# A change to a kernel

A Trainium2 kernel in raw Bass. Each change is traced through the code before it is run; then its result is given, and at the end why.

## The inputs

From the reference program:

~~~python
kernel_name = 'mk_xattn_ffn_d1_seqx_r8_a23d23'
~~~

The reference program's inputs, by name, type and shape:

~~~text
x: float32 [32, 64, 128]
ctx_1024: float32 [32, 64, 128]
fside_BxSx3_0: float32 [32, 64, 3]
L0_xattn_Wq: float32 [128, 128]
L0_xattn_bq: float32 [128]
L0_xattn_Wk: float32 [128, 128]
L0_xattn_bk: float32 [128]
L0_xattn_Wv: float32 [128, 128]
L0_xattn_bv: float32 [128]
L0_xattn_Wo: float32 [128, 128]
L0_xattn_bo: float32 [128]
L0_xattn_dist_emb: float32 [33, 16]
L0_ffn_gate_wi: float32 [128, 512]
L0_ffn_gate_bi: float32 [512]
L0_ffn_gate_wo: float32 [512, 128]
L0_ffn_gate_bo: float32 [128]
L0_ffn_exp_wi: float32 [8, 128, 512]
L0_ffn_exp_bi: float32 [8, 512]
L0_ffn_exp_wo: float32 [8, 512, 128]
L0_ffn_exp_bo: float32 [8, 128]
~~~

## The kernel

This version passes the check below. Parts that the changes do not touch are left out, as marked.

~~~python
from contextlib import ExitStack
import numpy as np
import concourse.bass as bass
from concourse import mybir
F32 = mybir.dt.float32
BF16 = mybir.dt.bfloat16
I32 = mybir.dt.int32
U32 = mybir.dt.uint32
ALU = mybir.AluOpType
ACT = mybir.ActivationFunctionType
AX = mybir.AxisListType
P = 128
SELU_ALPHA = 1.6732632423543772
SELU_SCALE = 1.0507009873554805
EPS = 1e-5
TWO_ONES = float(np.array([0x3F803F80], np.uint32).view(np.float32)[0])
MAX_DIST = 5.0
CAND = 32
CAP = 128
def build(nc, x, ctx_in, pos, Wq, bq, Wk, bk, Wv, bv, Wo, bo, emb, g_wi, g_bi, g_wo, g_bo, e_wi, e_bi, e_wo, e_bo, out):
    B, L, D = x.shape
    BINS1, H = emb.shape
    NB = BINS1 - 1
    HD = D // H
    T = B * L // P
    F = g_wi.shape[1]
    FC = F // P
    E = e_wi.shape[0]
    NG = 4
    TG = T // NG
    GTOK = TG * P
    BG = GTOK // L
    JB = P // NB
    IB = L // JB
    HP = H // 2
    JH = 8
    KBUF = 3
    RG = H // JH
    RP = JH * HD
    VW = 2 * HD + 2
    SC = HD ** -0.5
    SLOTS = E * CAP
    NC = T * CAND // P
    MEMB = 3 * E
    LABELS_AT = 4 * E
    XWW = LABELS_AT + 2
    CW = XWW - MEMB
    EB = 2
    NB2 = E // EB
    MAXRI = T * CAND // CAP
    assert (L, D, NB, HD, P // CAND, CAP) == (64, P, 32, 8, TG, P) and MAXRI == P // CAND
    FAR = 4.0 * B * L
    st = ExitStack()
    with st:
        def dram(name, shape, dt):
            return nc.dram_tensor(name, shape, dt, kind="Internal").ap()
        def sb(name, shape, dt, where=st):
            return where.enter_context(nc.sbuf_tensor(name, shape, dt))
        def sem(name):
            return st.enter_context(nc.semaphore(name))
        x2_dram = dram("x2_dram", [B * L, D], F32)
        bins_dram = dram("bins_dram", [T, JB, IB, 2, L], BF16)
        X = sb("X", [P, T, D], F32)
# ... lines 64 to 84 left out
        XW = sb("XW", [P, T, XWW], BF16)
# ... lines 86 to 96 left out
        CX = XN2
        XCT = early[:, 0:4 * GTOK].rearrange("p (a n) -> p a n", a=4)
        XN = early[:, 4 * GTOK:6 * GTOK].rearrange("p (a t d) -> p a t d", a=2, t=TG)
        XT, CT = XCT[:, 0:2, :], XCT[:, 2:4, :]
# ... lines 101 to 103 left out
        KT = sb("KT", [P, KBUF, GTOK], F32, ab)
        KD = sb("KD", [P, KBUF, JH, GTOK], F32, ab)
        QT = sb("QT", [P, NG, GTOK], F32, ab)
        VD = sb("VD", [P, B, HP, VW], F32, ab)
        BB = sb("BB", [P, 4, IB * P], BF16, ab)
        OH = sb("OH", [P, 2, IB * P], BF16, ab)
# ... lines 110 to 120 left out
        BD = sb("BD", [P, 3, H, JB], BF16, ab)
        PR = sb("PR", [P, 2, H, L], F32, ab)
        PT = sb("PT", [P, 2, HP, P], F32, ab)
        mx = sb("mx", [P, 2, H], F32, ab)
        rsum = sb("rsum", [P, H], F32, ab)
        AO = sb("AO", [P, 2, D], F32, ab)
        AOT = sb("AOT", [P, 2, P], F32, ab)
# ... lines 128 to 139 left out
        XC = sb("XC", [P, NC, MEMB], BF16)
        OC = sb("OC", [P, NC, D], F32)
        G2 = sb("G2", [P, NC, SLOTS], BF16)
        SG = sb("SG", [P, 2, FC, GTOK], F32)
        GE = sb("GE", [P, 2, GTOK], F32)
        GR = sb("GR", [P, 2, GTOK], F32)
        LG = sb("LG", [P, TG, D], F32)
# ... lines 147 to 162 left out
        XR = sb("XR", [P, E, D], F32)
        XG = sb("XG", [P, SLOTS], F32)
        he = sb("he", [P, 2, FC, CAP], F32)
        hr = sb("hr", [P, 2, FC, CAP], F32)
        SE = sb("SE", [P, E, FC, CAP], F32)
        eb_exp = sb("eb_exp", [P, E, FC], F32)
        eb_lin = sb("eb_lin", [P, E, FC], F32)
        memc = sb("memc", [P, NC, CW], BF16)
        wsl = sb("wsl", [P, E], F32)
        ebo_rows = sb("ebo_rows", [P, E, D], F32)
        row_i = sb("row_i", [P, E], I32)
        Yr = sb("Yr", [P, 2, 2, D], F32)
        Y3 = sb("Y3", [P, 3, E, D], BF16)
        pair = [st.enter_context(nc.psum_tensor(f"pair{i}", [P, 1024], F32)) for i in range(4)]
        bank = [pair[i // 2][:, 512 * (i % 2):512 * (i % 2) + 512] for i in range(8)]
        SPS = [bank[0], bank[1], bank[2], bank[3]]
        PTP = [bank[4], bank[5]]
        OPS, MPS = bank[6], bank[7]
        YB = [OPS, MPS, PTP[1], OPS]
        NY = len(YB)
        SCB = [PTP[0], SPS[0]]
        BKB = [SPS[1], SPS[2], SPS[3], SPS[0]]
        XRB = [SPS[2], SPS[3], MPS, MPS] + [PTP[0]] * (E // 2)
        RB = [OPS, MPS]
        LG2 = [[OPS, MPS]] * (NG - 1)
        LGB = [PTP[0], PTP[1], SPS[0], SPS[1]]
        KB, QB = [SPS[0], SPS[1], SPS[0], SPS[1]], [SPS[2], SPS[3], SPS[2], OPS]
        CTP, XTP = (0, 1, 0, 0), (1, 1, 0, 1)
        d_posq, oh_done, posq_tr, posq_done, bias_tr, perm_done, s_first, s_mm, pool_c, d_out, pool_seen = map(sem, (
            "d_posq", "oh_done", "posq_tr", "posq_done", "bias_tr", "perm_done", "s_first", "s_mm", "pool_c", "d_out", "pool_seen"))
        d_rows, xr_tr = map(sem, ("d_rows", "xr_tr"))
        d_xr = [sem(f"d_xr{e}") for e in range(E)]
        stats_ready, d_small, xn_done, d_wk, d_wv, d_wq, d_tab = map(sem, (
            "stats_ready", "d_small", "xn_done", "d_wk", "d_wv", "d_wq", "d_tab"))
        ct_tr, k_mm, v_mm, ct_ev, k_ev, v_ev, xt_tr, q_mm = map(sem, (
            "ct_tr", "k_mm", "v_mm", "ct_ev", "k_ev", "v_ev", "xt_tr", "q_mm"))
        xt_ev, q_ev, ge_done, d_gate, d_eb, d_ebi, d_ew, ao_tr, wo_mm = map(sem, (
            "xt_ev", "q_ev", "ge_done", "d_gate", "d_eb", "d_ebi", "d_ew", "ao_tr", "wo_mm"))
        aot_ev, sub_done, exp_done, pv_mm, p_tr, pt_ev, n2_tr, n2_ev = map(sem, (
            "aot_ev", "sub_done", "exp_done", "pv_mm", "p_tr", "pt_ev", "n2_tr", "n2_ev"))
        consts2, h_mm, sg_done, cnt_done, xc_mm, xc_ev = map(sem, (
            "consts2", "h_mm", "sg_done", "cnt_done", "xc_mm", "xc_ev"))
        xg_ev, eh_mm, se_done, he_done, dve_c = map(sem, (
            "xg_ev", "eh_mm", "se_done", "he_done", "dve_c"))
        x2_done, mv2_done, n2_done, ao_done, lg_mm, lg_ev, rank_mm = map(sem, (
            "x2_done", "mv2_done", "n2_done", "ao_done", "lg_mm", "lg_ev", "rank_mm"))
        cnt_half, dve_outer, g1_done, slot_mm, dve_inner, g2_done, ws_mm, wsl_done = map(sem, (
            "cnt_half", "dve_outer", "g1_done", "slot_mm", "dve_inner", "g2_done", "ws_mm", "wsl_done"))
        hr_done, y_mm, yb_done, y3_done, sc_mm, eb_mm, eb_row, rows_done = map(sem, (
            "hr_done", "y_mm", "yb_done", "y3_done", "sc_mm", "eb_mm", "eb_row", "rows_done"))
        g1_tr, g2_tr, gt2_ev, y0_done, yr_done, gt1_ev, back_mm, sum_mm = map(sem, (
            "g1_tr", "g2_tr", "gt2_ev", "y0_done", "yr_done", "gt1_ev", "back_mm", "sum_mm"))
        oc_done = [sem(f"oc_done{half}") for half in range(2)]
        x_back = [sem(f"x_back{q}") for q in range(NC)]
        mem_mm, mem_ev, g1_zero, vs_done, cnt_mm, i8_done, chosen = map(sem, (
            "mem_mm", "mem_ev", "g1_zero", "vs_done", "cnt_mm", "i8_done", "chosen"))
        w3_done, f_done, gb_mm, gb_ready, rsum_done, stats_done, rstd_done = map(sem, (
            "w3_done", "f_done", "gb_mm", "gb_ready", "rsum_done", "stats_done", "rstd_done"))
        var2_done, shift_done, pool_const, dve_const, d_late = map(sem, (
            "var2_done", "shift_done", "pool_const", "dve_const", "d_late"))
        WARM, IDENT, PART, KEYS, VD_ONES, NOUGHT, CONSTS, EBO_ZERO, LABELS = range(1, 10)
        VD_ZERO, BIASES, WQ_SCALED, BD_READY = 1, 2, 3, 3 + JB
        sq_done, root_done, bins_done = map(sem, ("sq_done", "root_done", "bins_done"))
        df_done, d2_done = ([sem(f"{name}_{who}") for who in ("dve", "pool")] for name in ("df_done", "d2_done"))
        by_maker = lambda sems, g: (sems[0], 1) if g == 0 else (sems[1], g)
        d_pos, d_binw = ([sem(f"{name}{g}") for g in range(NG)] for name in ("d_pos", "d_binw"))
        d_cx = [sem(f"d_cx{g}") for g in range(NG)]
        d_x = [sem(f"d_x{g}") for g in range(NG)]
        d_bb = [sem(f"d_bb{i}") for i in range(4)]
        d_kd = [sem(f"d_kd{g}") for g in range(NG)]
        d_zero = [sem(f"d_zero{a}") for a in range(1, KBUF)]
        def chain(eng, s, first=0):
            n = [0]
            def link(ins):
                n[0] += 1
                ins.then_inc(s, 1)
                eng.wait_ge(s, first + n[0])
            return link, n
        xt_dram = x.rearrange("b l d -> (b l) d").rearrange("(t p) d -> p t d", p=P)
        cx_dram = ctx_in.rearrange("b l d -> (b l) d").rearrange("(t p) d -> p t d", p=P)
        out_rows = out.rearrange("b l d -> (b l) d")
        out_dram = out_rows.rearrange("(t p) d -> p t d", p=P)
        col = lambda v: v.rearrange("(p a) -> p a", a=1)
        pos_dram = pos.rearrange("b l c -> (b l) c").rearrange("(t p) c -> p t c", p=P)
        row = lambda v: v.rearrange("(a n) -> a n", a=1)
        tiles = lambda g: slice(TG * g, TG * (g + 1))
        by_head = lambda a: a.rearrange("p (r j d) -> p r j d", r=RG, j=JH)
        by_turns = lambda a: a.rearrange("p (r d j) -> p r j d", r=RG, j=JH)
        nought = x2r[:, :, :].rearrange("p t d -> p (t d)")
        def store_bins(eng, g):
            eng.wait_ge(bins_done, g + 1)
            for b2 in range(2):
                eng.dma_start(bins_dram[tiles(g), :, :, b2, :].rearrange("t j i m -> (j i) t m"), binv[b2 * L:(b2 + 1) * L, tiles(g), :]
                              ).then_inc(d_binw[g], 16)
        block = st.enter_context(nc.Block())
        @block.sync
        def _(sp):
            def load_x(g):
                sp.dma_start(X[:, tiles(g), :], xt_dram[:, tiles(g), :]).then_inc(d_x[g], 16)
            def load_cx(g):
                sp.dma_start(CX[:, tiles(g), :], cx_dram[:, tiles(g), :]).then_inc(d_cx[g], 16)
            def load_pos(g):
                for b2 in range(2):
                    src = pos.rearrange("(t b) k c -> b t (k c)", b=2)[b2:b2 + 1, tiles(g)]
                    sp.dma_start(posk[b2 * L:(b2 + 1) * L, tiles(g)].rearrange("p t k c -> p t (k c)"),
                                 src.broadcast_to([L, TG, L * 3])).then_inc(d_pos[g], 16)
            def spread_bins(t):
                if t % TG == 0:
                    sp.wait_ge(d_binw[t // TG], 32)
                if t >= 4:
                    sp.wait_ge(oh_done, t - 3)
                sp.dma_start(BB[:, t % 4, :], bins_dram[t].rearrange("j i b m -> j (i b m)").unsqueeze(0).broadcast_to([NB, JB, IB * P])
                             ).then_inc(d_bb[t % 4], 16)
            def zero_keys(a):
                sp.wait_ge(pool_const, NOUGHT)
                sp.dma_start(KD[:, a], nought.unsqueeze(1).broadcast_to([P, JH, GTOK])).then_inc(d_zero[a - 1], 16)
            def spread_keys(g):
                sp.wait_ge(k_ev, g + 1)
                if g == 0:
                    sp.wait_ge(pool_const, KEYS)
                elif g < KBUF:
                    sp.wait_ge(d_zero[g - 1], 16)
                else:
                    sp.wait_ge(s_mm, TG * (g - KBUF + 1))
                for j in range(JH):
                    sp.dma_start(KD[j::JH, g % KBUF, j, :], KT[j::JH, g % KBUF, :]).then_inc(d_kd[g], 16)
            def load_expert(e):
                sp.dma_start(w_ei[:, e, :], e_wi[e]).then_inc(d_ew, 16)
                sp.dma_start(w_eo[:, e, :, :], e_wo[e].rearrange("(c p) h -> p c h", p=P)).then_inc(d_ew, 16)
# ... lines 292 to 346 left out
        def _(pool):
            link, _n = chain(pool, pool_c)
            def inverse_std(g):
                nc.gpsimd.tensor_tensor(rstd[:, tiles(g)], vare[:, tiles(g)], half_neg[:, :], ALU.pow).then_inc(rstd_done, 1)
            def differences(g):
                ts = tiles(g)
                pool.wait_ge(d_pos[g], 32)
                nc.gpsimd.tensor_tensor(df[:, ts], posq[:, ts, :].unsqueeze(2).broadcast_to([P, TG, L, 3]), posk[:, ts], ALU.subtract).then_inc(df_done[1], 1)
            def distances(g):
                ts = tiles(g)
                pool.wait_ge(sq_done, g + 1)
                link(nc.gpsimd.tensor_tensor(d2[:, ts], df[:, ts, :, 0], df[:, ts, :, 1], ALU.add))
                link(nc.gpsimd.tensor_tensor(d2[:, ts], d2[:, ts], df[:, ts, :, 2], ALU.add))
                nc.gpsimd.tensor_scalar(d2[:, ts], d2[:, ts], 1e-30, 1e30, ALU.max, ALU.min).then_inc(d2_done[1], 1)
# ... lines 361 to 416 left out
            nc.gpsimd.memset(G1[:, :, :].rearrange("p t n -> p (t n)").bitcast(F32), 0.0).then_inc(g1_zero, 1)
            def choose_ahead(g):
                ts = tiles(g)
                pool.wait_ge(i8_done, g + 1)
                link(nc.gpsimd.tensor_copy(i2f[:, ts, :], i8[:, ts, 0:2]))
                for k_ in range(2):
                    last = nc.gpsimd.tensor_tensor(eq[:, k_, ts], i2f[:, ts, k_:k_ + 1].broadcast_to([P, TG, E]),
                                                   exp_iota[:, :].unsqueeze(1).broadcast_to([P, TG, E]), ALU.subtract)
                link(last)
                link(nc.gpsimd.tensor_tensor(eq[:, :, ts], eq[:, :, ts], eq[:, :, ts], ALU.mult))
                link(nc.gpsimd.tensor_scalar(eq[:, :, ts], eq[:, :, ts], 1.0, -1.0, ALU.min, ALU.mult))
                link(nc.gpsimd.tensor_scalar(eq[:, :, ts], eq[:, :, ts], 1.0, None, ALU.add))
                link(nc.gpsimd.tensor_tensor(XW[:, ts, MEMB:LABELS_AT], eq[:, 0, ts], eq[:, 1, ts], ALU.add))
                link(nc.gpsimd.tensor_scalar(hit[:, 0:2, :].rearrange("p k t -> p t k"), i2f[:, ts, :], -1.0, float(E), ALU.mult, ALU.add))
                link(nc.gpsimd.tensor_scalar(hit[:, 0:2, :], hit[:, 0:2, :], 0.0, 1.0, ALU.max, ALU.min))
                link(nc.gpsimd.tensor_tensor(hit[:, 2, :], hit[:, 0, :], hit[:, 1, :], ALU.add))
                nc.gpsimd.tensor_scalar(Ub[:, ts], hit[:, 2, :], 1.0, None, ALU.min).then_inc(chosen, 1)
                pool.wait_ge(chosen, g + 1)
            def weights(ts):
                n = ts.stop - ts.start
                link(nc.gpsimd.tensor_tensor(w2[:, ts, :], v8[:, ts, 0:2], vs[:, ts].unsqueeze(2).broadcast_to([P, n, 2]), ALU.mult))
                for k_ in range(2):
                    last = nc.gpsimd.tensor_tensor(we[:, k_, ts], eq[:, k_, ts], w2[:, ts, k_:k_ + 1].broadcast_to([P, n, E]), ALU.mult)
                link(last)
                link(nc.gpsimd.tensor_tensor(Wt[:, ts, :], we[:, 0, ts], we[:, 1, ts], ALU.add))
                w3 = [XW[:, ts, s_ * E:(s_ + 1) * E] for s_ in range(3)]
                link(nc.gpsimd.tensor_copy(w3[0], Wt[:, ts, :]))
                link(nc.gpsimd.tensor_tensor(Wr[:, ts, :], Wt[:, ts, :], w3[0], ALU.subtract))
                link(nc.gpsimd.tensor_copy(w3[1], Wr[:, ts, :]))
                nc.gpsimd.tensor_tensor(w3[2], Wr[:, ts, :], w3[1], ALU.subtract).then_inc(w3_done, 1)
            for g in range(NG - 1):
                choose_ahead(g)
                if g < 2:
                    pool.wait_ge(vs_done, g + 1)
                    weights(tiles(g))
            pool.wait_ge(f_done, 1)
            pool.wait_ge(vs_done, 3)
            weights(slice(2 * TG, T))
            pool.wait_ge(d_rows, 16 * NG)
            pool.wait_ge(cnt_done, 1)
            rounds = pool.value_load(cnt_i[0:1, 0:1], min_val=1, max_val=MAXRI)
            with pool.Fori(0, rounds) as ro:
                with pool.Fori(ro * rounds, ro * rounds + rounds) as k:
                    for e in range(E):
                        pool.wait_ge(rows_done, k * E + e + 1)
                        pool.sem_inc(pool_seen, 1)
                        pool.indirect_dma_start(XR[:, e, :], None, x2_dram, bass.IndirectOffsetOnAxis(row_i[:, e:e + 1], 0),
                                                bounds_check=B * L - 1).then_inc(d_xr[e], 16)
        @block.scalar
        def _(act):
            act.dma_start(CX[:, tiles(0), :], cx_dram[:, tiles(0), :]).then_inc(d_cx[0], 16)
            act.dma_start(w_att[:, 1, :], Wk).then_inc(d_wk, 16)
            act.dma_start(CX[:, tiles(1), :], cx_dram[:, tiles(1), :]).then_inc(d_cx[1], 16)
            act.dma_start(w_att[:, 0, :], Wq).then_inc(d_wq, 16)
            act.dma_start(w_att[:, 2, :], Wv).then_inc(d_wv, 16)
            act.wait_ge(pool_const, WARM)
            nc.scalar.activation(junk[:, :], lnalpha[:, :], ACT.Sqrt)
            def evac_ct(g):
                act.wait_ge(ct_tr, g + 1)
                if g >= 2:
                    act.wait_ge(k_mm, g - 1)
                    act.wait_ge(v_mm, g - 1)
                nc.scalar.activation(CT[:, g % 2, :].rearrange("p (b i j) -> p b i j", b=BG, j=JB),
                                     PTP[CTP[g]][:, :].rearrange("p (b j i) -> p b i j", b=BG, j=JB), ACT.Copy).then_inc(ct_ev, 1)
            def evac_k(g):
                act.wait_ge(k_mm, g + 1)
                if g >= KBUF:
                    act.wait_ge(d_kd[g - KBUF], 16 * JH)
                nc.scalar.activation(KT[:, g % KBUF, :], KB[g][:, :], ACT.Identity, bias=bcols[:, 1:2]).then_inc(k_ev, 1)
            def values(g):
                act.wait_ge(v_mm, g + 1)
                for h2 in range(2):
                    q = slice(h2 * L, (h2 + 1) * L)
                    nc.scalar.activation(VD[q, BG * g:BG * (g + 1), :, h2 * HD:(h2 + 1) * HD],
                                         (OPS, MPS)[g % 2][q, :].rearrange("p (b c d) -> p b c d", b=BG, c=HP), ACT.Copy).then_inc(v_ev, 1)
            def evac_xt(g):
                act.wait_ge(xt_tr, g + 1)
                if g >= 2:
                    act.wait_ge(q_mm, g - 1)
                nc.scalar.activation(XT[:, g % 2, :], PTP[XTP[g]][:, :], ACT.Copy).then_inc(xt_ev, 1)
            def evac_q(g):
                act.wait_ge(q_mm, g + 1)
                nc.scalar.activation(QT[:, g, :], QB[g][:, :], ACT.Identity, bias=bcols[:, 3:4]).then_inc(q_ev, 1)
            def square(g):
                act.wait_ge(*by_maker(df_done, g))
                nc.scalar.activation(df[:, tiles(g)], df[:, tiles(g)], ACT.Square).then_inc(sq_done, 1)
            def root(g):
                act.wait_ge(*by_maker(d2_done, g))
                nc.scalar.activation(dv[:, tiles(g)], d2[:, tiles(g)], ACT.Sqrt).then_inc(root_done, 1)
            act.wait_ge(d_wk, 16)
            nc.scalar.activation(by_turns(w_k[:, :]), by_head(w_att[:, 1, :]), ACT.Copy).then_inc(perm_done, 1)
            evac_ct(0)
            act.wait_ge(d_small, 48)
            for i in range(2):
                last = nc.scalar.activation(by_turns(brow[:, 3 + i, :]), by_head(brow[:, i, :]), ACT.Copy)
            last.then_inc(perm_done, 1)
            evac_ct(1)
# ... lines 514 to 541 left out
            def aot(t):
                act.wait_ge(ao_tr, t + 1)
                if t == 0:
                    act.wait_ge(d_late, 32)
                if t >= 2:
                    act.wait_ge(wo_mm, t - 1)
                nc.scalar.activation(AOT[:, t % 2, :], MPS[:, 0:P], ACT.Identity, bias=bcols[:, 2:3]).then_inc(aot_ev, 1)
            def norm2(g):
                act.wait_ge(shift_done, g + 1)
                for t in range(TG * g, TG * g + TG):
                    last = nc.scalar.activation(XN2[:, t, :], X[:, t, :], ACT.Identity, scale=rstd[:, t:t + 1], bias=shift[:, t:t + 1])
                last.then_inc(n2_done, 1)
            def evac_n2(g):
                act.wait_ge(n2_tr, g + 1)
                if g == 0:
                    act.wait_ge(s_mm, T)
                nc.scalar.activation(XN2T[:, GTOK * g:GTOK * (g + 1)], PTP[g % 2][:, :], ACT.Copy).then_inc(n2_ev, 1)
# ... lines 559 to 591 left out
            def bias_rows(i):
                act.wait_ge(eb_mm, i + 1)
                nc.scalar.activation(ebo_rows[0:1, 4 * i:4 * i + 4, :].rearrange("a e h -> a (e h)"), SPS[2 + i][0:1, :], ACT.Copy).then_inc(eb_row, 1)
# ... lines 595 to 597 left out
            def experts(k):
                def turn_candidates(half):
                    act.wait_ge(g1_tr, k * 2 + half + 1)
                    nc.scalar.activation(GT1[:, half * (T // 2):(half + 1) * (T // 2), :].rearrange("p t n -> p (t n)"),
                                         PTP[half][:, :].bitcast(BF16), ACT.Copy).then_inc(gt1_ev, 1)
                def turn_back(b):
                    act.wait_ge(g2_tr, k * NB2 + b + 1)
                    nc.scalar.activation(GT2[:, :, EB * b:EB * b + EB, :], PTP[b % 2][:, :].bitcast(BF16).rearrange("p (q e n) -> p q e n", q=NC, e=EB),
                                         ACT.Copy).then_inc(gt2_ev, 1)
                def weigh(i):
                    if i == 0:
                        act.wait_ge(wsl_done, k + 1)
                    act.wait_ge(y_mm, k * NY + i + 1)
                    for j in range(2):
                        e = 2 * i + j
                        last = nc.scalar.activation(Y3[:, 0, e, :], YB[i][:, j * D:(j + 1) * D], ACT.Identity, scale=wsl[:, e:e + 1])
                    last.then_inc(y0_done, 1)
                turn_candidates(0)
                turn_candidates(1)
# ... lines 617 to 620 left out
                for e in range(E):
# ... lines 622 to 632 left out
                    if e % 2 == 1 and e >= 3:
                        weigh((e - 3) // 2)
                weigh(NY - 1)
            act.wait_ge(cnt_done, 1)
            rounds = act.value_load(cnt_i[0:1, 0:1], min_val=1, max_val=MAXRI)
# ... lines 638 to 641 left out
        def _(dve):
            link, _n = chain(dve, dve_c)
            def statistics(g):
                dve.wait_ge(d_x[g], 16)
                for t in range(TG * g, TG * g + TG):
                    last = nc.vector.bn_stats(stats[:, t, :], X[:, t, :])
                link(last)
                for t in range(TG * g, TG * g + TG):
                    last = nc.vector.bn_aggr(mv[:, t, :], stats[:, t, :])
                link(last)
                nc.vector.tensor_scalar(vare[:, tiles(g)], mv[:, tiles(g), 1], EPS, None, ALU.add).then_inc(stats_ready, 1)
            def normalise(g):
                dve.wait_ge(rstd_done, g + 1)
                if g >= 2:
                    dve.wait_ge(xt_tr, g - 1)
                for t in range(TG * g, TG * g + TG):
                    last = nc.vector.tensor_scalar(XN[:, g % 2, t % TG, :], X[:, t, :], mv[:, t, 0:1], rstd[:, t:t + 1], ALU.subtract, ALU.mult)
                last.then_inc(xn_done, 1)
            def negative_bins(g):
                ts = tiles(g)
                dve.wait_ge(root_done, g + 1)
                link(nc.vector.tensor_scalar(dv[:, ts], dv[:, ts], NB / MAX_DIST, 2.0 ** 23, ALU.mult, ALU.add))
                link(nc.vector.tensor_scalar(rt[:, ts], dv[:, ts], -2.0 ** 23, None, ALU.add))
                link(nc.vector.scalar_tensor_tensor(out=sm[:, ts], in0=rt[:, ts], scalar=(MAX_DIST / NB) ** 2, in1=rt[:, ts], op0=ALU.mult, op1=ALU.mult))
                link(nc.vector.tensor_tensor(near[:, ts], sm[:, ts], d2[:, ts], ALU.is_gt))
                nc.vector.tensor_tensor(binv[:, ts, :], near[:, ts], rt[:, ts], ALU.subtract).then_inc(bins_done, 1)
            def shifts2(g):
                dve.wait_ge(rstd_done, NG + g + 1)
                nc.vector.scalar_tensor_tensor(out=shift[:, tiles(g)], in0=mv[:, tiles(g), 0], scalar=-1.0, in1=rstd[:, tiles(g)], op0=ALU.mult, op1=ALU.mult).then_inc(shift_done, 1)
            def one_hot(t):
                dve.wait_ge(d_bb[t % 4], 16 * (t // 4 + 1))
                if t >= 2:
                    dve.wait_ge(s_mm, t - 1)
                nc.vector.tensor_scalar(OH[:, t % 2, :], BB[:, t % 4, :], bin_id[:, 0:1], None, ALU.is_equal).then_inc(oh_done, 1)
            def add_bo(g):
                if g == 0:
                    dve.wait_ge(d_late, 32)
                link(nc.vector.tensor_tensor(X[:, tiles(g), :], X[:, tiles(g), :], bo_b[:, :].unsqueeze(1).broadcast_to([P, TG, D]), ALU.add))
# ... lines 680 to 710 left out
            dve.wait_ge(d_pos[0], 32)
            nc.vector.tensor_tensor(df[:, first], posq[:, first, :].unsqueeze(2).broadcast_to([P, TG, L, 3]), posk[:, first], ALU.subtract).then_inc(df_done[0], 1)
            dve.wait_ge(bias_tr, 1)
            link(nc.vector.tensor_copy(bcols[:, 1:3], OPS[:, 1:3]))
# ... lines 715 to 735 left out
            dve.wait_ge(d_tab, 32)
            link(nc.vector.tensor_tensor(tab[:, :], tab[:, :], tab_last[:, :], ALU.subtract))
            link(nc.vector.tensor_copy(tab_h[:, 0], tab[:, :]))
            link(nc.vector.tensor_tensor(tab_r[:, :], tab[:, :], tab_h[:, 0], ALU.subtract))
            link(nc.vector.tensor_copy(tab_h[:, 1], tab_r[:, :]))
            link(nc.vector.tensor_tensor(tab_h[:, 2], tab_r[:, :], tab_h[:, 1], ALU.subtract))
            for j in range(JB):
                nc.vector.tensor_scalar(BD[:, :, :, j], tab_h[:, :, :], jmask[:, j:j + 1], None, ALU.mult).then_inc(dve_const, 1)
# ... lines 744 to 746 left out
            for t in range(T):
# ... lines 748 to 752 left out
                nc.vector.tensor_tensor(PR[:, t % 2].rearrange("p h (i k) -> p h i k", i=2), rows,
                                        mx[:, t % 2].unsqueeze(2).unsqueeze(3).broadcast_to([P, H, 2, L // 2]), ALU.subtract).then_inc(sub_done, 1)
                if t + 2 < T:
                    one_hot(t + 2)
                if t >= 1:
                    after_attention(t - 2 if t >= 2 else None, t - 1)
                if t + 1 < NG:
                    negative_bins(t + 1)
# ... lines 761 to 771 left out
            def gate_logits(g, us, n, o):
                dve.wait_ge(lg_mm, n)
                nc.vector.tensor_tensor(LG[:, us, :], o[:, :].rearrange("p (t h) -> p t h", t=TG)[:, us, :],
                                        gbo_b[:, :].unsqueeze(1).broadcast_to([P, us.stop - us.start, D]), ALU.add).then_inc(lg_ev, 1)
                dve.wait_ge(lg_ev, n)
            def top(g, us):
                for u in range(us.start, us.stop):
                    last = nc.vector.max(v8[:, TG * g + u, :], LG[:, u, :])
                link(last)
                for u in range(us.start, us.stop):
                    last = nc.vector.max_index(i8[:, TG * g + u, :], v8[:, TG * g + u, :], LG[:, u, :])
                return last
            def shares(ts):
                link(nc.vector.tensor_tensor(vs[:, ts], v8[:, ts, 0], v8[:, ts, 1], ALU.add))
                nc.vector.reciprocal(vs[:, ts], vs[:, ts]).then_inc(vs_done, 1)
            def choose_last():
                ts = tiles(NG - 1)
                link(nc.vector.tensor_copy(i2f[:, ts, :], i8[:, ts, 0:2]))
                for k_ in range(2):
                    last = nc.vector.tensor_tensor(eq[:, k_, ts], i2f[:, ts, k_:k_ + 1].broadcast_to([P, TG, E]),
                                                   exp_iota[:, :].unsqueeze(1).broadcast_to([P, TG, E]), ALU.is_equal)
                link(last)
                link(nc.vector.tensor_tensor(XW[:, ts, MEMB:LABELS_AT], eq[:, 0, ts], eq[:, 1, ts], ALU.add))
                nc.vector.reduce_max(Ub[:, ts], XW[:, ts, MEMB:LABELS_AT], AX.X).then_inc(f_done, 1)
            for g in range(NG):
                for c in range(FC):
# ... lines 798 to 805 left out
                    if g >= 1 and c in (1, FC - 1):
                        half = c // 2
                        us = slice(2 * half, 2 * half + 2)
                        gate_logits(g - 1, us, 2 * (g - 1) + half + 1, LG2[g - 1][half])
                        last = top(g - 1, us)
# ... lines 811 to 814 left out
                if g == 0:
# ... lines 816 to 819 left out
                    for t in range(T - TG, T):
                        last = nc.vector.tensor_scalar(XN2[:, t, :], X[:, t, :], mv[:, t, 0:1], rstd[:, t:t + 1], ALU.subtract, ALU.mult)
                    last.then_inc(n2_done, 1)
                    dve.wait_ge(d_ebi, 16)
# ... lines 824 to 828 left out
            for u in range(TG):
                one = slice(u, u + 1)
                gate_logits(NG - 1, one, 2 * (NG - 1) + u + 1, LGB[u])
                last = top(NG - 1, one)
            link(last)
            choose_last()
            shares(slice(2 * TG, T))
            dve.wait_ge(rank_mm, 1)
            link(nc.vector.scalar_tensor_tensor(out=rank[:, :], in0=Ub[:, :], scalar=-FAR, in1=MPS[:, 0:T], op0=ALU.mult, op1=ALU.add))
            def pick_candidates():
                for j in range(TG):
                    last = nc.vector.tensor_tensor(G1[:, j::TG, j * CAND:(j + 1) * CAND],
                                                   rank[:, j::TG].unsqueeze(2).broadcast_to([P, NC, CAND]),
                                                   slot_iota[:, 0:CAND].unsqueeze(1).broadcast_to([P, NC, CAND]), ALU.is_equal)
                last.then_inc(g1_done, 1)
            def count_rounds():
                dve.wait_ge(cnt_mm, 1)
                link(nc.vector.reduce_max(cnt[:, :], PTP[0][:, 0:2 * T], AX.X))
                link(nc.vector.tensor_scalar(cnt[:, :], cnt[:, :], float(CAP - 1), float(CAP), ALU.add, ALU.max))
                link(nc.vector.tensor_scalar(cnt_i[:, :], cnt[:, :], float(MAXRI * CAP), None, ALU.min))
                nc.vector.tensor_scalar(cnt_i[:, :], cnt_i[:, :], CAP.bit_length() - 1, None, ALU.logical_shift_right).then_inc(cnt_done, 1)
            def members_out(done):
                dve.wait_ge(mem_mm, done)
                nc.vector.tensor_copy(memc[:, :, :], OPS[:, 0:NC * CW].rearrange("p (q w) -> p q w", w=CW)).then_inc(mem_ev, 1)
            dve.wait_ge(g1_zero, 1)
            pick_candidates()
            count_rounds()
            members_out(1)
            dve.wait_ge(cnt_done, 1)
            rounds = dve.value_load(cnt_i[0:1, 0:1], min_val=1, max_val=MAXRI)
            ISTEPS = 2
            def experts(k):
                ilink, inn = chain(dve, dve_inner, k * ISTEPS)
                def pick_slots(e):
                    nc.vector.tensor_tensor(G2[:, :, e * CAP:(e + 1) * CAP], slot[:, :, e:e + 1].broadcast_to([P, NC, CAP]),
                                            slot_iota[:, :].unsqueeze(1).broadcast_to([P, NC, CAP]), ALU.is_equal).then_inc(g2_done, 1)
                def row_of_slots(e):
                    dve.wait_ge(sum_mm, k * E + e + 1)
                    nc.vector.tensor_copy(row_i[:, e:e + 1], RB[e % 2][:, e:e + 1]).then_inc(rows_done, 1)
                def evac_xg(e):
                    dve.wait_ge(xr_tr, k * E + e + 1)
                    nc.vector.tensor_copy(XG[:, e * CAP:(e + 1) * CAP], XRB[e][:, 0:CAP]).then_inc(xg_ev, 1)
                def selu(e):
                    dve.wait_ge(he_done, k * E + e + 1)
                    for c in range(FC // 2, FC):
                        last = nc.vector.tensor_scalar(hr[:, e % 2, c, :], bank[e % 4][:, c * CAP:(c + 1) * CAP],
                                                       eb_lin[:, e, c:c + 1], -SELU_ALPHA, ALU.add, ALU.max)
                    last.then_inc(hr_done, 1)
                    dve.wait_ge(hr_done, k * E + e + 1)
                    nc.vector.scalar_tensor_tensor(out=SE[:, e], in0=he[:, e % 2], scalar=SELU_ALPHA, in1=hr[:, e % 2],
                                                   op0=ALU.min, op1=ALU.add).then_inc(se_done, 1)
                def weigh_rest(i):
                    dve.wait_ge(y0_done, k * NY + i + 1)
                    for j in range(2):
                        e = 2 * i + j
                        last = nc.vector.scalar_tensor_tensor(out=Yr[:, i % 2, j], in0=YB[i][:, j * D:(j + 1) * D], scalar=wsl[:, e:e + 1],
                                                              in1=Y3[:, 0, e, :], op0=ALU.mult, op1=ALU.subtract)
                    last.then_inc(yr_done, 1)
                    dve.wait_ge(yr_done, k * NY + i + 1)
                    es = slice(2 * i, 2 * i + 2)
                    nc.vector.tensor_copy(Y3[:, 1, es], Yr[:, i % 2]).then_inc(yb_done, 1)
                    dve.wait_ge(yb_done, k * NY + i + 1)
                    nc.vector.tensor_tensor(Y3[:, 2, es], Yr[:, i % 2], Y3[:, 1, es], ALU.subtract).then_inc(y3_done, 1)
                pick_slots(0)
                row_of_slots(0)
                pick_slots(1)
                for e in range(2, E - 1):
                    pick_slots(e)
                    row_of_slots(e - 1)
                evac_xg(0)
                pick_slots(E - 1)
                row_of_slots(E - 2)
                row_of_slots(E - 1)
                dve.wait_ge(g2_done, k * E + E)
                ilink(nc.vector.tensor_scalar(slot[:, :, :], slot[:, :, :], -float(CAP), None, ALU.add))
                evac_xg(1)
                evac_xg(2)
                dve.wait_ge(ws_mm, k + 1)
                ilink(nc.vector.reduce_sum(wsl[:, :], OPS[:, 0:3 * E].rearrange("p (e s) -> p e s", s=3), AX.X))
                nc.vector.tensor_scalar(wsl[:, :], wsl[:, :], SELU_SCALE, None, ALU.mult).then_inc(wsl_done, 1)
                selu(0)
                evac_xg(3)
                for e in range(1, E):
                    if e >= 3 and e + 1 < E:
                        evac_xg(e + 1)
                    selu(e)
                    if e == 1:
                        dve.wait_ge(wsl_done, k + 1)
                    if e % 2 == 1 and e >= 3:
                        weigh_rest((e - 3) // 2)
                assert inn[0] == ISTEPS, inn
                weigh_rest(NY - 1)
                for half in range(2):
                    qs = slice(2 * half, 2 * half + 2)
                    dve.wait_ge(sc_mm, k * 2 + half + 1)
                    nc.vector.tensor_tensor(OC[:, qs, :], OC[:, qs, :], SCB[half][:, :].rearrange("p (q h) -> p q h", q=NC)[:, qs, :], ALU.add).then_inc(oc_done[half], 1)
                    dve.wait_ge(oc_done[half], k + 1)
            def back(ro):
                for q in range(NC):
                    dve.wait_ge(back_mm, ro * NC + q + 1)
                    nc.vector.tensor_tensor(X[:, tiles(q), :], X[:, tiles(q), :], BKB[q][:, :].rearrange("p (t h) -> p t h", t=TG), ALU.add).then_inc(x_back[q], 1)
            with dve.Fori(0, rounds) as ro:
                olink, on = chain(dve, dve_outer, ro * 3)
                dve.wait_ge(slot_mm, ro + 1)
                olink(nc.vector.scalar_tensor_tensor(out=slot[:, :, :], in0=memc[:, :, 0:E], scalar=-FAR,
                                                     in1=MPS[:, 0:NC * E].rearrange("p (q e) -> p q e", e=E), op0=ALU.mult, op1=ALU.add))
                with dve.Fori(ro * rounds, ro * rounds + rounds) as k:
                    experts(k)
                back(ro)
                for q in range(NC):
# ... lines 939 to 946 left out
        def _(pe):
            mm, tr = nc.tensor.matmul, nc.tensor.transpose
            def ctx_transposes(g):
                pe.wait_ge(d_cx[g], 16)
                if g >= 2:
                    pe.wait_ge(ct_ev, g - 1 if g == 2 else g)
                for u in range(TG):
                    last = tr(PTP[CTP[g]][:, u * P:(u + 1) * P], CX[:, TG * g + u, :], ident[:, :])
                last.then_inc(ct_tr, 1)
            def project_k(g):
                pe.wait_ge(ct_ev, g + 1)
                if g >= 2:
                    pe.wait_ge(k_ev, g - 1)
                mm(KB[g][:, :], w_k[:, :], CT[:, g % 2, :], start=True, stop=True).then_inc(k_mm, 1)
# ... lines 961 to 973 left out
            def x_transposes(g):
                pe.wait_ge(xn_done, g + 1)
                if g in (0, 2):
                    pe.wait_ge(ct_ev, (2, 0, NG)[g])
                else:
                    pe.wait_ge(xt_ev, g // 2 + 1)
                for u in range(TG):
                    last = tr(PTP[XTP[g]][:, u * P:(u + 1) * P], XN[:, g % 2, u, :], ident[:, :])
                last.then_inc(xt_tr, 1)
            def project_q(g):
                pe.wait_ge(xt_ev, g + 1)
                if g == 2:
                    pe.wait_ge(q_ev, 1)
                if g == 3:
                    pe.wait_ge(v_ev, 2 * NG)
                mm(QB[g][:, :], w_q[:, :], XT[:, g % 2, :], start=True, stop=True).then_inc(q_mm, 1)
# ... lines 990 to 1019 left out
            def biases(t):
# ... lines 1021 to 1023 left out
                if t < 2:
                    pe.wait_ge((k_ev, q_ev)[t], NG - t)
                else:
                    pe.wait_ge(sub_done, t - 1)
                pe.wait_ge(oh_done, t + 1)
# ... lines 1029 to 1033 left out
            def scores(t, turn):
# ... lines 1035 to 1040 left out
                for r in range(RG):
                    ih, rows = (r + turn) % 2, slice(r * RP, (r + 1) * RP)
                    for b2 in range(2):
                        q0 = (t % TG) * P + b2 * L
# ... lines 1045 to 1047 left out
            def p_transposes(t):
                pe.wait_ge(exp_done, t + 1)
                for half in range(2):
                    if t >= 1:
                        pe.wait_ge(pt_ev, 2 * (t - 1) + half + 1)
                    else:
                        pe.wait_ge(xt_ev, NG)
                    for c in range(4):
                        cc = 4 * half + c
                        last = tr(PTP[half][:, c * P:(c + 1) * P], PR[:, t % 2, 2 * cc:2 * cc + 2, :].rearrange("p h k -> p (h k)"), ident[:, :])
                    last.then_inc(p_tr, 1)
            def p_v(t):
                if t >= 1:
                    pe.wait_ge(ao_done, t)
                else:
                    pe.wait_ge(q_ev, NG)
                for c in range(HP):
                    if c % 4 == 0:
                        pe.wait_ge(pt_ev, 2 * t + c // 4 + 1)
                    for b2 in range(2):
                        last = mm(OPS[b2 * L:(b2 + 1) * L, c * VW:(c + 1) * VW], PT[:, t % 2, c, b2 * L:(b2 + 1) * L],
                                  VD[:, 2 * t + b2, c, :], start=True, stop=True)
                last.then_inc(pv_mm, 1)
            def ao_transpose(t):
                pe.wait_ge(ao_done, t + 1)
                if t >= 1:
                    pe.wait_ge(x2_done, t)
                tr(MPS[:, 0:P], AO[:, t % 2, :], ident[:, :]).then_inc(ao_tr, 1)
            def out_project(t):
                pe.wait_ge(aot_ev, t + 1)
                if t == 0:
                    pe.wait_ge(d_late, 32)
                mm(MPS[:, P:2 * P], AOT[:, t % 2, :], w_att[:, 3, :], start=True, stop=True).then_inc(wo_mm, 1)
# ... lines 1081 to 1088 left out
            def n2_transposes(g):
                pe.wait_ge(n2_done, g + 1)
                if g >= 2:
                    pe.wait_ge(n2_ev, g - 1)
                else:
                    pe.wait_ge(pt_ev, 2 * (T - 1 + g) - 1 + g)
                for u in range(TG):
                    last = tr(PTP[g % 2][:, u * P:(u + 1) * P], XN2[:, TG * g + u, :], ident[:, :])
                last.then_inc(n2_tr, 1)
            def hidden(g, c):
                n = FC * g + c
                if n == 0:
                    pe.wait_ge(d_gate, 64)
                if n in (0, 2):
                    pe.wait_ge(sub_done, T - 1 + n // 2)
                if c == 0:
                    pe.wait_ge(n2_ev, g + 1)
                if n >= 4:
                    pe.wait_ge(sg_done, n - 3)
                mm(SPS[n % 4][:, :], w_gi[:, c * P:(c + 1) * P], XN2T[:, GTOK * g:GTOK * (g + 1)], start=True, stop=True).then_inc(h_mm, 1)
# ... lines 1109 to 1127 left out
            def gate_correction():
                for c in range(FC):
                    last = mm(OPS[:, 0:D], neg_alpha[:, :], w_go[:, c, :], start=(c == 0), stop=(c == FC - 1))
                last.then_inc(gb_mm, 1)
            def expert_correction(i, c):
                if i == 0 and c == 0:
                    pe.wait_ge(d_ew, 16 * 2 * E)
                last = mm(SPS[2 + i][0:1, :], neg_alpha[:, 0:1], w_eo[:, 4 * i:4 * i + 4, c, :], start=(c == 0), stop=(c == FC // 2 - 1))
                if c == FC // 2 - 1:
                    last.then_inc(eb_mm, 1)
            def logits(g, u):
# ... lines 1139 to 1144 left out
                if g >= 1 and u % 2 == 0 and not last_group:
                    pe.wait_ge(lg_ev, 2 * (g - 1) + u // 2 + 1)
                o = LGB[u] if last_group else LG2[g][u // 2]
                for c in range(FC):
                    last = mm(o[:, u * D:(u + 1) * D], SG[:, g % 2, c, u * P:(u + 1) * P], w_go[:, c, :], start=(c == 0), stop=(c == FC - 1))
# ... lines 1150 to 1184 left out
            def members(done):
                pe.wait_ge(g1_done, done)
                for q in range(NC):
                    for j in range(TG):
                        last = mm(OPS[:, q * CW:(q + 1) * CW], G1[:, TG * q + j, :], XW[:, TG * q + j, MEMB:], start=(j == 0), stop=(j == TG - 1))
                last.then_inc(mem_mm, 1)
                pe.wait_ge(mem_ev, done)
                for q in range(NC - 1):
                    mm(MPS[:, (q + 1) * E:NC * E].rearrange("p (q e) -> p q e", e=E), ones_bf[:, :],
                       memc[:, q:q + 1, 0:E].broadcast_to([P, NC - 1 - q, E]), start=(q == 0), stop=False, skip_group_check=True)
                mm(MPS[:, 0:NC * E].rearrange("p (q e) -> p q e", e=E), lower[:, :], memc[:, :, 0:E], start=False, stop=True,
                   skip_group_check=True).then_inc(slot_mm, 1)
            def experts(ro, k):
                def sums_of_slots(e):
                    pe.wait_ge(g2_done, k * E + e + 1)
                    if e >= 2:
                        pe.wait_ge(rows_done, k * E + e - 1)
                    for label in range(2):
                        for q in range(NC):
                            last = mm(RB[e % 2][:, e:e + 1], G2[:, q, e * CAP:(e + 1) * CAP], memc[:, q, E + label:E + label + 1],
                                      start=(label == 0 and q == 0), stop=(label == 1 and q == NC - 1))
                    last.then_inc(sum_mm, 1)
                def g1_transposes(half):
                    pb = PTP[half][:, :].bitcast(BF16)
                    if half == 0:
                        pe.wait_ge(cnt_done, 1)
                    for u in range(T // 2):
                        last = tr(pb[:, u * P:(u + 1) * P], G1[:, half * (T // 2) + u, :], ident_bf[:, :])
                    last.then_inc(g1_tr, 1)
                def weights_of_candidates():
                    pe.wait_ge(w3_done, 3)
                    for q in range(NC):
                        for j in range(TG):
                            last = mm(bank[0][:, q * MEMB:(q + 1) * MEMB], G1[:, TG * q + j, :], XW[:, TG * q + j, 0:MEMB], start=(j == 0), stop=(j == TG - 1))
                    last.then_inc(xc_mm, 1)
                def weights_of_slots():
                    pe.wait_ge(rows_done, k * E + E)
                    pe.wait_ge(xc_ev, k + 1)
                    for e in range(E):
                        for q in range(NC):
                            last = mm(OPS[:, 3 * e:3 * e + 3], G2[:, q, e * CAP:(e + 1) * CAP], XC[:, q, e:MEMB:E], start=(q == 0), stop=(q == NC - 1))
                    last.then_inc(ws_mm, 1)
                def g2_transposes(b):
                    pe.wait_ge(g2_done, k * E + EB * b + EB)
                    if b >= 2:
                        pe.wait_ge(gt2_ev, k * NB2 + b - 1)
                    else:
                        pe.wait_ge(gt1_ev, k * 2 + b + 1)
                    pb = PTP[b % 2][:, :].bitcast(BF16)
                    for q in range(NC):
                        for u in range(EB):
                            e = EB * b + u
                            last = tr(pb[:, (q * EB + u) * P:(q * EB + u + 1) * P], G2[:, q, e * CAP:(e + 1) * CAP], ident_bf[:, :])
                    last.then_inc(g2_tr, 1)
                def rows_transposed(e):
                    pe.wait_ge(d_xr[e], k * 16 + 16)
                    if e == 2:
                        pe.wait_ge(rows_done, k * E + E)
                    if e >= 3:
                        pe.wait_ge(xg_ev, k * E + e)
                    if e == 4:
                        pe.wait_ge(gt2_ev, k * NB2 + NB2)
                    tr(XRB[e][:, 0:P], XR[:, e, :], ident[:, :]).then_inc(xr_tr, 1)
                def hidden(e):
                    pe.wait_ge(xg_ev, k * E + e + 1)
                    if e == 0:
                        pe.wait_ge(xc_ev, k + 1)
                    if e >= 4:
                        pe.wait_ge(se_done, k * E + e - 3)
                    b = bank[e % 4]
                    for c in range(FC):
                        last = mm(b[:, c * CAP:(c + 1) * CAP], w_ei[:, e, c * P:(c + 1) * P], XG[:, e * CAP:(e + 1) * CAP],
                                  start=True, stop=True)
                    last.then_inc(eh_mm, 1)
                def output(e):
                    i, j = e // 2, e % 2
                    pe.wait_ge(se_done, k * E + e + 1)
                    if e == 0:
                        pe.wait_ge(wsl_done, k + 1)
                        pe.wait_ge(d_eb, 16)
                        pe.wait_ge(eb_row, 2)
                    if e == E - 2:
                        pe.wait_ge(yr_done, k * NY + 1)
                    o = YB[i][:, j * D:(j + 1) * D]
                    mm(o, ones_row[:, :], ebo_rows[:, e, :], start=True, stop=False)
                    for c in range(FC):
                        last = mm(o, SE[:, e, c, :], w_eo[:, e, c, :], start=False, stop=(c == FC - 1))
                    if j == 1:
                        last.then_inc(y_mm, 1)
                def scatter(i, half):
                    pe.wait_ge(y3_done, k * NY + i + 1)
                    for q in range(2 * half, 2 * half + 2):
                        for e in range(2 * i, 2 * i + 2):
                            for s in range(3):
                                last = mm(SCB[half][:, q * D:(q + 1) * D], GT2[:, q, e, :], Y3[:, s, e, :],
                                          start=(i == 0 and q == 2 * half and e == 0 and s == 0), stop=(e == E - 1 and s == 2), skip_group_check=True)
                    return last
                sums_of_slots(0)
                g1_transposes(0)
                sums_of_slots(1)
                g1_transposes(1)
                sums_of_slots(2)
                weights_of_candidates()
                sums_of_slots(3)
                g2_transposes(0)
                sums_of_slots(4)
                sums_of_slots(5)
                rows_transposed(0)
                sums_of_slots(6)
                g2_transposes(1)
                hidden(0)
                sums_of_slots(7)
                rows_transposed(1)
                g2_transposes(2)
                hidden(1)
                rows_transposed(2)
                weights_of_slots()
                hidden(2)
                g2_transposes(3)
                rows_transposed(3)
                output(0)
                hidden(3)
                for e in range(4, E):
                    rows_transposed(e)
                    output(e - 3)
                    hidden(e)
                output(E - 3)
                scatter(0, 0)
                scatter(0, 1)
                output(E - 2)
                output(E - 1)
                for half in range(2):
                    for i in range(1, NY - 1):
                        scatter(i, half)
                for half in range(2):
                    scatter(NY - 1, half).then_inc(sc_mm, 1)
            def back(ro, done):
                for q in range(NC):
                    if q % 2 == 0:
                        pe.wait_ge(oc_done[q // 2], done)
                    for j in range(TG):
                        last = mm(BKB[q][:, j * D:(j + 1) * D], GT1[:, TG * q + j, :], OC[:, q, :], start=True, stop=True)
                    last.then_inc(back_mm, 1)
            members(1)
            expert_correction(1, 1)
# ... lines 1330 to 1336 left out
_INS = ['x', 'ctx_1024', 'fside_BxSx3_0', 'L0_xattn_Wq', 'L0_xattn_bq', 'L0_xattn_Wk', 'L0_xattn_bk', 'L0_xattn_Wv',
        'L0_xattn_bv', 'L0_xattn_Wo', 'L0_xattn_bo', 'L0_xattn_dist_emb', 'L0_ffn_gate_wi', 'L0_ffn_gate_bi',
        'L0_ffn_gate_wo', 'L0_ffn_gate_bo', 'L0_ffn_exp_wi', 'L0_ffn_exp_bi', 'L0_ffn_exp_wo', 'L0_ffn_exp_bo']
def kernel(**inputs):
# ... lines 1341 to 1346 left out
    for name in _INS:
        a = _np.ascontiguousarray(inputs[name])
        arrays[f"in_{name}_dram"] = a
        args.append(nc.dram_tensor(f"in_{name}_dram", a.shape, _mybir.dt.from_np(a.dtype), kind="ExternalInput").ap())
    out = nc.dram_tensor("out_dram", inputs['x'].shape, _mybir.dt.float32, kind="ExternalOutput").ap()
    build(nc, *args, out)
    r = _run(nc, [arrays], core_ids=[0])
    return r.results[0]["out_dram"]
~~~

## The check

Each version is built for the chip and then run in the instruction-level simulator with its race detector on. The run must end, and the outputs must be finite and agree with the reference within bounds. A version can fail by a data race, a semaphore race, a deadlock, NaN or inf, wrong values, a read of memory that it has not written, or a refusal by the build. The simulator fills memory that was never written with NaN and refuses most reads of bytes that still belong to an earlier tile. The race detector takes semaphore waits and drains, with what follows from them, as order. Queue order serves between TensorE's matmuls and transposes, except in the row-tile case below; on another engine it does not order a compute instruction's write after an earlier compute instruction's read, whatever the distance. It also counts as data races, when nothing orders them, two engines on one PSUM bank and 32-partition quadrant, reads included; two matmuls from different row tiles of one tiling mode into one bank and quadrant; and two Pool instructions in which different Q7 cores both read or both write the same 16 partitions, the cores being counted from each operand's start partition. A wait on an engine's compute instruction covers its earlier compute instructions. Most reads of SBUF or PSUM bytes last written under another tensor's name are refused, padding included.

## Change 1, to the kernel above

~~~diff
--- before.py
+++ after.py
@@ -462,6 +462,14 @@
                         pool.sem_inc(pool_seen, 1)
                         pool.indirect_dma_start(XR[:, e, :], None, x2_dram, bass.IndirectOffsetOnAxis(row_i[:, e:e + 1], 0),
                                                 bounds_check=B * L - 1).then_inc(d_xr[e], 16)
+                    for i in range(NY - 1):
+                        es = slice(2 * i, 2 * i + 2)
+                        pool.wait_ge(yr_done, k * NY + i + 1)
+                        pool.sem_inc(pool_seen, 1)
+                        nc.gpsimd.tensor_copy(Y3[:, 1, es], Yr[:, i % 2]).then_inc(yb_done, 1)
+                        pool.wait_ge(yb_done, k * NY + i + 1)
+                        pool.sem_inc(pool_seen, 1)
+                        nc.gpsimd.tensor_tensor(Y3[:, 2, es], Yr[:, i % 2], Y3[:, 1, es], ALU.subtract).then_inc(y3_done, 1)
         @block.scalar
         def _(act):
             act.dma_start(CX[:, tiles(0), :], cx_dram[:, tiles(0), :]).then_inc(d_cx[0], 16)
@@ -879,11 +887,15 @@
                                                    op0=ALU.min, op1=ALU.add).then_inc(se_done, 1)
                 def weigh_rest(i):
                     dve.wait_ge(y0_done, k * NY + i + 1)
+                    if i >= 2:
+                        dve.wait_ge(y3_done, k * NY + i - 1)
                     for j in range(2):
                         e = 2 * i + j
                         last = nc.vector.scalar_tensor_tensor(out=Yr[:, i % 2, j], in0=YB[i][:, j * D:(j + 1) * D], scalar=wsl[:, e:e + 1],
                                                               in1=Y3[:, 0, e, :], op0=ALU.mult, op1=ALU.subtract)
                     last.then_inc(yr_done, 1)
+                    if i < NY - 1:
+                        return
                     dve.wait_ge(yr_done, k * NY + i + 1)
                     es = slice(2 * i, 2 * i + 2)
                     nc.vector.tensor_copy(Y3[:, 1, es], Yr[:, i % 2]).then_inc(yb_done, 1)
~~~

### Trace

1. The hunks, in the diff's order.
 - Pool, after the eight gathers of each `k`: a loop `i = 0..NY-2`. It waits on `yr_done`, copies `Yr[:, i % 2]` to `Y3[:, 1, es]` (`yb_done` +1), waits on `yb_done`, and subtracts into `Y3[:, 2, es]` (`y3_done` +1). It also adds six `pool_seen` increments per `k`.
 - DVE `weigh_rest`: a new wait `y3_done >= k*NY + i - 1` for `i >= 2`.
 - DVE `weigh_rest`: an early return for `i < NY - 1`, so only `i = 3` still runs its copy and subtract on DVE.

2. Operands. `YB` has four entries of two experts each, so NY = 4 and E = 8. `Y3[:, 1, es]` and `Yr[:, i % 2]` are both [128, 2, 128], one bf16 and one fp32, and both in SBUF. Pool touches no PSUM here. Both new instructions start at partition 0, so each Q7 core keeps to its own 16 partitions, and the `yb_done` wait orders the subtract after the copy. The operands are legal and no space is added.

3. Can Pool's new waits block progress? At k=0, Pool issues eight gathers behind `rows_done` 1..8. DVE makes all of those before `selu(0)`. Pool then waits for `yr_done` 1, which DVE gives in `weigh_rest(0)` at e=3 with no `y3_done` wait. `weigh_rest(2)` needs `y3_done` 1 and `weigh_rest(3)` needs 2, from Pool trips 0 and 1, whose `yr_done` 1 and 2 come earlier. There is no cycle. The printed lines contain no wait on `pool_seen`.

4. Is `Yr` overwritten too soon? Trip 2 reuses half 0 and waits for `y3_done` 1. Trip 3 reuses half 1 and waits for `y3_done` 2. In each case Pool's last reader of that half has finished. For the next k, DVE first passes `sc_mm`, which follows PE's wait `y3_done >= k*4 + 4`. That value needs all four increments, Pool's trip 2 included. Closed.

5. Is `Y3` overwritten under the previous k's scatter? Pool waits for the new `yr_done`. That follows `y0_done`, then `y_mm`, from outputs that TensorE issues after the old scatters. DVE's `sc_mm` waits also cover those scatters. Closed.

6. `yb_done` now has two makers: Pool for trips 0, 1 and 2, DVE for trip 3. At k=0 Pool trip 2 runs `pool.wait_ge(yr_done, 3)`, the copy (+1), then `pool.wait_ge(yb_done, 3)`. DVE trip 3 runs its copy with +1 on the same semaphore. Does anything place DVE's increment after Pool's third? `weigh_rest(3)` waits for `y0_done` 4, `y3_done` 2 and its own `yr_done` 4. `y3_done` 2 proves only that Pool trips 0 and 1 ended.

7. Could the `y0_done` 4 path carry the missing order? It comes from ACT `weigh(3)` after `y_mm` 4, which TensorE gives at `output(7)`. Before that TensorE ran only `scatter(0, 0)` and `scatter(0, 1)`, which wait for `y3_done` 1, and `output(6)`, which waits for `yr_done` 1. `scatter(2, half)` comes after `output(7)`. So nothing on that path covers Pool trip 2.

8. The result on `yb_done`: with the count at 2, DVE's trip 3 copy may bring it to 3 while Pool's trip 2 copy is still running. Pool's wait for 3 can then be met by DVE's increment, and Pool's subtract would read `Y3[:, 1, 4:6]` unfinished. The Trainium skill's GPSIMD page says that consecutive Pool instructions do not hold each other back across cores, so queue order does not mend the ambiguity.

9. `y3_done` has the same fault. DVE's trip 3 subtract waits for `yb_done` 4, which needs Pool's trip 2 copy but not its subtract. DVE's increment can therefore take `y3_done` from 2 to 3. TensorE's wait in `scatter(2, half)` is for exactly 3, so it may pass while Pool is still writing `Y3[:, 2, 4:6]`. The wait for 4 in `scatter(3, half)` is sound but comes later.

10. Does real timing hide it? DVE reaches trip 3 only after outputs 6 and 7 and ACT's weighing, so Pool has probably finished trip 2 and the values would probably be right. The detector counts only waits and drains and what follows from them, and none orders the two makers.

11. Forecast: the semaphore race on `yb_done` at value 3, two engines' increments being able to meet Pool's wait, is met first, with `y3_done` at 3 next. The data race on `Y3` is only a consequence. Deadlock and build refusal found no support. The bodies of `experts` left out on ACT print no use of either semaphore, and the verdict does not rest on them.

Verdict before the run: it fails with a semaphore race (chance of passing: 5 in 100).

### Result

The version failed with a semaphore race.

~~~text
SemaphoreRace: DVE (I-1820) increments semaphore 181:yb_done from 3 to 4 and is not ordered after Pool (I-517)'s wait for it >= 3, which can be met by Pool (I-515) (incremented it to 3) and also by this update: on hardware the wait may pass after either.
~~~

## Trying a fix

Steps 6 to 9 found this: I-515 and I-517 are Pool's copy and the wait for 3, and I-1820 is DVE's trip 3 copy taking `yb_done` to 4. DVE must wait for Pool's third `y3_done` before copying, which orders both semaphores.

~~~diff
--- before.py
+++ after.py
@@ -897,4 +897,5 @@
                     if i < NY - 1:
                         return
+                    dve.wait_ge(y3_done, k * NY + i)
                     dve.wait_ge(yr_done, k * NY + i + 1)
                     es = slice(2 * i, 2 * i + 2)
~~~

At `i = 3` the wait asks for `k*NY + 3`, which Pool's trip 2 subtract gives after its `yb_done` wait. DVE's copy and subtract therefore follow every increment and wait in question. Trip 2 needs only `yr_done` 3, issued earlier by DVE, so no cycle arises. The remaining risk is the additional `pool_seen` count: a left-out line could wait on that semaphore, though no printed line does. Chance of passing: 86 in 100.

The patched version passed the check.

The run confirms that the wait for `y3_done` 3 removes the reported race and exposes no later fault; the patched version was not run on a chip. It cures both semaphores and keeps Pool's trips, giving up any overlap of DVE's trip 3 copy and subtract with Pool's trip 2. "every increment and wait in question" is too wide: TensorE's wait for 3 need not come first. "only `yr_done` 3" omits Pool's own `yb_done` 3. "must wait for Pool's third `y3_done` before copying" is too strict: by the rule below, a wait for `yb_done` 3 before the copy and for `y3_done` 3 before the subtract would also order both semaphores; not run.

## Why change 1 failed

Here, where each increment is 1, an increment that a wait for at least a count did not count must be ordered after the wait or after the increments that it counted. In the passing kernel DVE alone incremented both semaphores, and it waited for each copy before its subtract. The patch restores that order across two makers.

On a chip the reported wait alone may do little, since both Pool instructions give each core the same partitions. The twin on `y3_done` is a real hazard by the code: DVE's increment can make 3 while Pool's trip 2 subtract is unfinished, so TensorE may read `Y3[:, 2, 4:6]` early. Timing makes that rare; not run.

The trace in hindsight. The forecast was right. Steps 6 and 7 decided it: `y3_done` 2 leaves Pool trip 2 uncovered, and the `y0_done` 4 path adds nothing. The message confirms the `yb_done` wait at 3.

Step 2's "the `yb_done` wait orders the subtract after the copy" does not hold for trip 2, where DVE's increment can also meet that wait. Step 8 is right that the count is ambiguous, but it errs in drawing from the GPSIMD page of the Trainium skill that Pool's subtract would read `Y3[:, 1, 4:6]` unfinished. That page's hazard is a read of partitions a different core wrote, and a core starts the next instruction after its own share. Both instructions start at partition 0, as step 2 says, so that stale read is not supported.

Step 9's second fault on `y3_done` stands by the code; the message does not name it, and the patched version orders DVE's increment after Pool's third. Step 10 is a guess at timing, not run.

To carry over. When a second engine comes to increment a semaphore, check every wait on it for at least a count: ask whether each increment that the wait does not count is ordered after that wait or after the increments it counts, and if not, add that order or give each maker its own semaphore.
